# A change to a kernel

A Trainium2 kernel in raw Bass. Each change is traced through the code before it is run; then its result is given, and at the end why.

## The inputs

From the reference program:

~~~python
kernel_name = 'mk_xattn_ffn_d1_seqx_r8_1c531d'
~~~

The reference program's inputs, by name, type and shape:

~~~text
x: float32 [32, 128, 128]
ctx_1024: float32 [32, 128, 128]
L0_ffn_router_w: float32 [16, 128]
L0_ffn_router_bias: float32 [16]
L0_ffn_bank_mag: float32 [16, 128, 256]
L0_ffn_bank_freq: float32 [16, 128, 256]
L0_ffn_bank_phase: float32 [16, 256]
L0_ffn_bank_down: float32 [16, 256, 128]
L0_ffn_norm_w: float32 [128]
~~~

## The kernel

This version passes the check below. Parts that the changes do not touch are left out, as marked.

~~~python
from contextlib import ExitStack
import numpy as np
import concourse.bass as bass
from concourse import mybir
F32 = mybir.dt.float32
BF16 = mybir.dt.bfloat16
I32 = mybir.dt.int32
U32 = mybir.dt.uint32
ALU = mybir.AluOpType
ACT = mybir.ActivationFunctionType
AX = mybir.AxisListType
P = 128
B = 32
HEADS = 16
HEAD = P // HEADS
JH = 4
CHUNKS = 4
CHUNK = P // CHUNKS
GRP = 4
NG = B // GRP
E = 16
H = 256
K = 2
TOK = B * P
ROW = 132
REG = TOK + P
NULL_ROW = E * REG
NT = TOK * K // P + E
TG = 8
PAIRS = TG // 2
NTG = NT // TG
ZEROED = 10
DROP = 1 << 20
LN_EPS, RMS_EPS = 1e-5, 1e-6
TWO_PI = 2 * np.pi
MAGIC = 1.5 * 2.0 ** 23
C_CQ, C_SQ, C_CK, C_SK, C_CAUSAL, C_IDENT, C_BEFORE, C_ONES, C_HEAD, C_SELECT = (P * i for i in range(10))
C_IOTA = 10 * P
C_BASE = C_IOTA + E
C_TILE = C_BASE + E
C_END = C_TILE + NT
def constants():
    c = np.zeros((P, C_END), np.float64)
    pos = np.arange(P)[:, None]
    f = np.arange(P)[None, :]
    head, pair, odd = f // HEAD, (f % HEAD) // 2, f % 2
    gamma = 1.0 - np.exp(np.linspace(np.log(1.0 / 32.0), np.log(1.0 / 512.0), HEADS))[head]
    scale = ((2.0 * pair + 0.4 * HEAD) / (1.4 * HEAD)) ** (pos / 512.0)
    angle = pos / 10000.0 ** (pair / (HEAD // 2))
    sign = np.where(odd == 1, 1.0, -1.0)
    grow, shrink = scale * gamma ** pos, 1.0 / (scale * gamma ** pos)
    c[:, C_CQ:C_CQ + P] = np.cos(angle) * grow
    c[:, C_SQ:C_SQ + P] = np.sin(angle) * sign * grow
    c[:, C_CK:C_CK + P] = np.cos(angle) * shrink
    c[:, C_SK:C_SK + P] = (np.sin(angle) * sign * shrink)[:, np.arange(P) ^ 1]
    c[:, C_CAUSAL:C_CAUSAL + P] = f % CHUNK >= pos % CHUNK
    c[:, C_HEAD:C_HEAD + P] = pos // HEAD == head
    g, ch, d = np.arange(P) // 32, np.arange(P) // HEAD % CHUNKS, np.arange(P) % HEAD
    c[:, C_SELECT:C_SELECT + P] = ((ch[:, None] == g[None, :]) & (g[:, None] == ch[None, :]) & (d[:, None] == d[None, :]))
    c[:, C_IDENT:C_IDENT + P] = f == pos
    c[:, C_BEFORE:C_BEFORE + P] = pos < f
    c[:, C_ONES:C_ONES + P] = 1.0
    c[:, C_IOTA:C_IOTA + E] = np.arange(E)
    c[:, C_BASE:C_BASE + E] = np.arange(E) * REG
    c[:, C_TILE:C_TILE + NT] = np.arange(NT)
    return c.astype(np.float32)
def output_rows():
    s, b, k = np.meshgrid(np.arange(P), np.arange(B), np.arange(K), indexing="ij")
    return np.ascontiguousarray((k * TOK + b * P + s).reshape(P, B * K).astype(np.int32))
def wait(eng, sem, value):
    if not isinstance(value, int) or value > 0:
        eng.wait_ge(sem, value)
def build(nc, x, ctx_in, router_w, router_bias, bank_mag, bank_freq, bank_phase, bank_down, norm_w,
          consts, rows_of, out):
    xg = nc.dram_tensor("routed_rows", (NULL_ROW + P, ROW), F32).ap()
    yg = nc.dram_tensor("expert_outputs", (K * TOK, P), F32).ap()
# ... lines 77 to 80 left out
    with ExitStack() as st:
        def sb(name, cols, dt=F32, parts=P):
            return st.enter_context(nc.sbuf_tensor(name, [parts, cols], dt))
        def sem(name):
            return st.enter_context(nc.semaphore(name))
        cst = sb("cst", C_END)
# ... lines 87 to 91 left out
        ca = sb("ca", B * P)
# ... lines 93 to 105 left out
        qexp, kexp, vexp, kT, qT = ([turned[:, (2 * a + i) * 4 * P:(2 * a + i + 1) * 4 * P] for i in range(2)]
                                    for a in range(5))
# ... lines 108 to 110 left out
        before_v = [masked[:, (8 + 3 * i) * P:(11 + 3 * i) * P] for i in range(2)]
# ... lines 112 to 144 left out
        ps = st.enter_context(nc.psum_tensor("ps", [P, 8, 512], F32))
        SC, P_STATE = [ps[:, i, :] for i in range(2)], ps[:, 2, 0:3 * P]
        PQ, PK = ps[:, 4, :], ps[:, 5, :]
        P_OT, P_X2 = ps[:, 6, 0:P], ps[:, 6, :]
        P_O, P_LG, P_POS, P_CNT = ps[:, 7, 0:P], ps[:, 7, P:P + GRP * E], ps[:, 7, 256:256 + GRP * E], ps[:, 7, 384:384 + E]
        P_XT, P_HT, P_DOWN = [ps[:, 4, 0:2 * P], ps[:, 7, 0:2 * P]], ps[:, 5, :], ps[:, 6, 0:2 * P]
# ... lines 151 to 168 left out
        def wait_apart(eng, *counts):
            for c, v in counts:
                if not isinstance(v, int) or v > 0:
                    eng.wait_ge(c, v)
                    eng.sem_inc(s["waited"], 1)
        def diag(t, outer, dims):
            return bass.AP(tensor=t.tensor, offset=t.offset, ap=[t.ap[0], [P + outer, 4]] + dims)
        def by_head(t):
            return diag(t, HEAD, [[32, 4], [1, HEAD]])
        def by_group_pairs(t):
            return diag(t, 32, [[2, 16], [1, 2]])
        def head_view(a):
            return a.rearrange("p (g j d) -> p j g d", g=4, j=JH)
        def group_pairs(a):
            return a.rearrange("p (g i two) -> p g i two", g=4, two=2)
        def swap(a):
            return a.rearrange("p (i two) -> p i two", two=2)[:, :, ::-1]
        def pairs(a):
            return a.rearrange("p (i two) -> p i two", two=2)
        def batch(t, n, width=P):
            return t[:, bass.ds(n * width, width)]
        def groups_loop(eng, body):
            body(0)
            body(1)
            with eng.Fori(2, NG - 1) as G:
                body(G)
            for G in range(NG - 1, NG + 2):
                body(G)
        def is_in(G, lo, hi):
            return not isinstance(G, int) or lo <= G < hi
        def tiles_loop(eng, body):
            for T in range(4):
                body(T, T % 2)
            with eng.Fori(2, NTG // 2) as u:
                body(u * 2, 0)
                body(u * 2 + 1, 1)
            body(NTG, 0)
            body(NTG + 1, 1)
        def table(eng, t, T, max_val):
            _, values = nc.values_load_multi_w_load_instructions(
                t[0:1, bass.ds(T * TG, TG)], engines=[eng.engine], min_val=0, max_val=max_val,
                skip_runtime_bounds_check_because="the table is made of sums of counts, and capped where it is written")
            return values
        def results_loop(eng, body):
            body(0, 0)
            body(1, 1)
            with eng.Fori(1, NG // 2) as u:
                body(u * 2, 0)
                body(u * 2 + 1, 1)
            body(NG, 0)
            body(NG + 1, 1)
        def t_in(T, lo, hi):
            return not isinstance(T, int) or lo <= T < hi
        block = st.enter_context(nc.Block())
        @block.sync
        def _(sp):
            sp.dma_start(cst[:, :], consts).then_inc(s["consts_in"], 16)
            sp.dma_start(rw[:, :], router_w).then_inc(s["small_in"], 16)
            sp.dma_start(rbias[:, :], router_bias.rearrange("(o e) -> o e", o=1).to_broadcast([P, E])).then_inc(s["small_in"], 16)
            sp.dma_start(nw[:, :], norm_w.rearrange("(o f) -> o f", o=1).to_broadcast([P, P])).then_inc(s["small_in"], 16)
            sp.dma_start(rowid[:, :], rows_of).then_inc(s["small_in"], 16)
            with sp.Fori(0, NG) as g:
                sp.dma_start(batch(xa, g, GRP * P).rearrange("p (b f) -> p b f", b=GRP),
                             x_v[:, bass.ds(g * GRP, GRP), :]).then_inc(s["x_in"], 16)
                sp.dma_start(batch(ca, g, GRP * P).rearrange("p (b f) -> p b f", b=GRP),
                             ctx_v[:, bass.ds(g * GRP, GRP), :]).then_inc(s["ctx_in"], 16)
                wait_apart(sp, (s["x_in"], 16 * g + 16), (s["ctx_in"], 16 * g + 16))
            wmf_v = wmf[:, :].rearrange("d (e m h) -> d e m h", e=E, m=2)
            sp.dma_start(wmf_v[:, :, 0, :], bank_mag.rearrange("e d h -> d e h")).then_inc(s["w_in"], 16)
            sp.dma_start(wmf_v[:, :, 1, :], bank_freq.rearrange("e d h -> d e h")).then_inc(s["freq_in"], 16)
            sp.dma_start(wdn[:, :].rearrange("p (e c d) -> p e c d", e=E, c=2),
                         bank_down.rearrange("e (c p) d -> p e c d", c=2)).then_inc(s["w_in"], 16)
            sp.dma_start(phase[:, :], bank_phase.rearrange("(o e) h -> o (e h)", o=1).to_broadcast([P, E * H])).then_inc(s["phase_in"], 16)
            sp.wait_ge(s["pad_ready"], 2)
            sp.dma_start(xg[NULL_ROW:NULL_ROW + P, :], pad[:, :]).then_inc(s["fills_done"], 16)
            sp.wait_ge(s["tab"], 3)
            with sp.Fori(0, E // TG) as half:
                for row in table(sp, fill_i, half, NULL_ROW - P):
                    sp.dma_start(xg[bass.ds(row, P), :], pad[:, :]).then_inc(s["fills_done"], 16)
            sp.wait_ge(s["tab_ready"], 1)
            sp.wait_ge(s["fills_done"], 16 * (E + 1))
            sp.wait_ge(s["rows_scattered"], 16 * GRP * K * NG)
            def tiles(T, par):
                if not t_in(T, 0, NTG):
                    return
                wait_apart(sp, (s["idx_copied"], T - 1), (s["xt_turned"], PAIRS * (T - 1)))
                for i, base in enumerate(table(sp, tb_i, T, NULL_ROW)):
                    sp.dma_start(xt[par][:, i * ROW:(i + 1) * ROW], xg[bass.ds(base, P), :]).then_inc(xt_in[par], 16)
            tiles_loop(sp, tiles)
            for p in range(PAIRS):
                sp.wait_ge(o_scattered[p], 32 * NTG)
            def load_outputs(g, par):
                if not t_in(g, 0, NG):
                    return
                wait_apart(sp, (o12_in[par], 16 * (g - par)))
                for k, o in enumerate((o1, o2)):
                    sp.dma_start(batch(o, g, GRP * P).rearrange("p (b f) -> p b f", b=GRP),
                                 yg_v[:, k, bass.ds(g * GRP, GRP), :]).then_inc(o12_in[par], 16)
            results_loop(sp, load_outputs)
            with sp.Fori(0, NG) as g:
                wait_apart(sp, (s["out_ready"], g + 1))
                sp.dma_start(out_v[:, bass.ds(g * GRP, GRP), :],
                             batch(o1, g, GRP * P).rearrange("p (b f) -> p b f", b=GRP)).then_inc(s["out_done"], 16)
            sp.wait_ge(s["out_done"], 16 * NG)
        @block.tensor
        def _(pe):
# ... lines 275 to 277 left out
            def turn_qk(m, par):
                pe.wait_ge(s["q_exp"], m + 1)
                wait(pe, s["q_copied"], m)
                for j in range(4):
                    mm = pe.transpose(PQ[:, j * P:(j + 1) * P], qexp[par][:, j * P:(j + 1) * P], identity)
                mm.then_inc(s["q_turned"], 1)
                pe.wait_ge(s["k_exp"], m + 1)
                wait(pe, s["k_copied"], m)
                for g in range(4):
                    mm = pe.transpose(PK[:, g * P:(g + 1) * P], kexp[par][:, g * P:(g + 1) * P], identity)
                mm.then_inc(s["k_turned"], 1)
                pe.wait_ge(s["v_before"], 3 * m + 3)
                wait(pe, s["state_done"], m)
                for g in range(4):
                    mm = pe.matmul(ps[32 * g:32 * g + 32, 2, 0:3 * P], kexp[par][:, g * (P + 32):g * (P + 32) + 32],
                                   before_v[par], start=True, stop=True)
                mm.then_inc(s["state_sum"], 1)
            def scores(n, i):
                par = i % 2
                pe.wait_ge(s["q_copied"], n + 1)
                pe.wait_ge(s["k_copied"], n + 1)
                wait(pe, s["masked_done"], n - 1)
                for g in range(4):
                    for c in range(CHUNKS):
                        rows = slice(c * CHUNK, (c + 1) * CHUNK)
                        mm = pe.matmul(SC[par][rows, g * P:(g + 1) * P],
                                       kT[par][:, g * P + c * CHUNK:g * P + (c + 1) * CHUNK],
                                       qT[i].rearrange("p (j s) -> p j s", j=JH)[:, :, rows], start=True, stop=True)
                mm.then_inc(s["scores_done"], 1)
            def values(n, par, turned_groups):
                pe.wait_ge(s["masked_done"], n + 1)
                pe.wait_ge(s["v_exp"], 4 * n + 4)
                wait(pe, s["ot_copied"], n)
                wait(pe, s["xln_copied"], turned_groups)
                for j in range(JH):
                    for g in range(4):
                        h = slice((4 * g + j) * 32, (4 * g + j + 1) * 32)
                        mm = pe.matmul(P_OT[32 * g:32 * g + 32, j * CHUNK:(j + 1) * CHUNK], vexp[par][:, h], sm[par][:, h],
                                       start=True, stop=True)
                mm.then_inc(s["av_done"], 1)
            def outputs(n, i, lg_groups, pos_groups):
                pe.wait_ge(s["ot_copied"], n + 1)
                pe.wait_ge(s["state_done"], n + 1)
                wait(pe, s["x2_done"], n)
                wait(pe, s["lg_done"], lg_groups)
                wait(pe, s["posb_done"], pos_groups)
                for j in range(JH):
                    for c in range(1, CHUNKS):
                        pe.matmul(head_view(P_O[c * CHUNK:(c + 1) * CHUNK, :])[:, j],
                                  qT[i][:, j * P + c * CHUNK:j * P + (c + 1) * CHUNK],
                                  head_view(state[i][:, (c - 1) * P:c * P])[:, j], start=True, stop=False)
                    for c in range(CHUNKS):
                        mm = pe.matmul(head_view(P_O[c * CHUNK:(c + 1) * CHUNK, :])[:, j], oT[:, j * CHUNK:(j + 1) * CHUNK],
                                       cst[:, C_SELECT + c * CHUNK:C_SELECT + (c + 1) * CHUNK], start=(c == 0), stop=True)
                mm.then_inc(s["o_turned"], 1)
            def turn_xln(R):
                pe.wait_ge(s["xln_done"], GRP * R + GRP)
                wait(pe, s["ot_copied"], GRP * R + 6 if not isinstance(R, int) else min(GRP * R + 6, B))
                for b in range(GRP):
                    mm = pe.transpose(P_X2[:, b * P:(b + 1) * P], xln[:, b * P:(b + 1) * P], identity)
                mm.then_inc(s["xln_turned"], 1)
            def logits(R):
                pe.wait_ge(s["xln_copied"], R + 1)
                pe.wait_ge(s["x2_done"], GRP * R + 6 if not isinstance(R, int) else min(GRP * R + 6, B))
                for b in range(GRP):
                    mm = pe.matmul(P_LG[:, b * E:(b + 1) * E], xlnT[:, b * P:(b + 1) * P], rwT[:, :], start=True, stop=True)
                mm.then_inc(s["logits_done"], 1)
            def positions(R):
                pe.wait_ge(s["sel_done"], R + 1)
                pe.wait_ge(s["macc_copied"], R + 1)
                pe.wait_ge(s["x2_done"], GRP * R + 8 if not isinstance(R, int) else min(GRP * R + 8, B))
                pe.matmul(P_POS, before_b[:, :], msel[:, :], start=True, stop=False)
                for b in range(GRP - 1):
                    pe.matmul(P_POS[:, (b + 1) * E:].rearrange("p (b e) -> p b e", e=E), ones_b[:, :],
                              msel[:, b * E:(b + 1) * E].unsqueeze(1).to_broadcast([P, GRP - 1 - b, E]), start=False, stop=False)
                pe.matmul(P_POS.rearrange("p (b e) -> p b e", e=E), ones_b[:, :],
                          macc_b[:, :].unsqueeze(1).to_broadcast([P, GRP, E]), start=False, stop=True).then_inc(s["pos_done"], 1)
            pe.wait_ge(s["rw_copied"], 1)
            turn_qk(0, 0)
            def body(G):
                for i in range(GRP):
                    n = GRP * G + i
                    if is_in(G, 0, NG):
                        scores(n, i)
                    if i == 3 and is_in(G, 1, NG + 1):
                        turn_xln(G - 1)
                    if is_in(G, 0, NG) and not (isinstance(G, int) and n + 1 >= B):
                        turn_qk(n + 1, (i + 1) % 2)
                    if not isinstance(G, int) or 0 <= n - 2 < B:
                        outputs(n - 2, (i - 2) % 4, G - 1, G - 1 if i >= 2 else G - 2)
                    if not isinstance(G, int) or 0 <= n - 1 < B:
                        values(n - 1, (i + 1) % 2, G if i == 3 else G - 1)
                    if i == 3 and is_in(G, 1, NG + 1):
                        logits(G - 1)
                    if i == 1 and is_in(G, 2, NG + 2):
                        positions(G - 2)
            groups_loop(pe, body)
            pe.wait_ge(s["macc_copied"], NG + 1)
            pe.matmul(P_CNT, ones_b[:, :], macc_b[:, :], start=True, stop=True).then_inc(s["cnt_done"], 1)
            pe.wait_ge(s["w_in"], 32)
            pe.wait_ge(s["freq_scaled"], 1)
            pe.wait_ge(s["tab_ready"], 1)
            def turn_x(T, par, p):
                m = PAIRS * T + p
                wait(pe, s["xt_copied"], m - 1)
                for i in range(2):
                    t = 2 * p + i
                    mm = pe.transpose(P_XT[p % 2][:, i * P:(i + 1) * P], xt[par][:, t * ROW:t * ROW + P], identity)
                mm.then_inc(s["xt_turned"], 1)
            def turn_h(m, q):
                pe.wait_ge(s["hid_done"], m + 1)
                wait(pe, s["h_copied"], m)
                for c in range(4):
                    mm = pe.transpose(P_HT[:, c * P:(c + 1) * P], hb[q][:, c * P:(c + 1) * P], identity)
                mm.then_inc(s["h_turned"], 1)
            def mag_freq(m, q, experts):
                wait(pe, s["tanh_done"], m - 1)
                wait(pe, s["abs_done"], m - 1)
                wait(pe, s["relu_done"], 2 * (m - 1))
                pe.wait_ge(s["xt_copied"], m + 1)
                for i, e in enumerate(experts):
                    for c in range(2):
                        mm = pe.matmul(ps[:, 2 * q + c, i * H:(i + 1) * H], xtT[q][:, i * P:(i + 1) * P],
                                       wmf[:, bass.ds(e * (2 * H) + c * H, H)], start=True, stop=True)
                mm.then_inc(s["mf_done"], 1)
            def down(m, q, experts):
                pe.wait_ge(s["h_copied"], m + 1)
                wait(pe, s["o_copied"], m)
                for i, e in enumerate(experts):
                    for c in range(2):
                        mm = pe.matmul(P_DOWN[:, i * P:(i + 1) * P], hT[q][:, (2 * i + c) * P:(2 * i + c + 1) * P],
                                       wdn[:, bass.ds(e * (2 * P) + c * P, P)], start=(c == 0), stop=(c == 1))
                mm.then_inc(s["down_done"], 1)
# ... lines 411 to 432 left out
        def _(act):
            act.wait_ge(s["rw_turned"], 1)
            act.copy(rwT[:, :], P_LG[:, 0:E]).then_inc(s["rw_copied"], 1)
            def take_qk(m, i):
                par = i % 2
                act.wait_ge(s["q_turned"], m + 1)
                wait(act, s["scores_done"], m - 1)
                act.copy(qT[i][:, :], PQ).then_inc(s["q_copied"], 1)
                act.wait_ge(s["k_turned"], m + 1)
                act.copy(kT[par][:, :], PK).then_inc(s["k_copied"], 1)
            def expand_v(m, g, par):
                wait_apart(act, (s["ctx_in"], 16 * g + 16), (s["av_done"], m - 1))
                for c in range(CHUNKS):
                    rows = slice(c * CHUNK, (c + 1) * CHUNK)
                    act.copy(vexp[par][rows, :].rearrange("p (h c d) -> p h c d", c=CHUNKS, d=HEAD)[:, :, c, :],
                             batch(ca, m)[rows, :].rearrange("p (h d) -> p h d", d=HEAD)).then_inc(s["v_exp"], 1)
            def earlier_v(m, g, par):
                wait_apart(act, (s["ctx_in"], 16 * g + 16), (s["state_sum"], m - 1))
                for c in range(1, CHUNKS):
                    act.copy(before_v[par][0:c * CHUNK, (c - 1) * P:c * P],
                             batch(ca, m)[0:c * CHUNK, :]).then_inc(s["v_before"], 1)
            def normalise_q(m, g, i):
                if i == 0:
                    act.wait_ge(s["ln1_shift"], g + 1)
                wait(act, s["q_mul"], 2 * (m - 1))
                act.activation(xn[i % 2][:, :], batch(xa, m), ACT.Identity, scale=rstd1[:, bass.ds(m, 1)],
                               bias=shift1[:, bass.ds(m, 1)]).then_inc(s["xn_done"], 1)
            def normalise(R):
                act.wait_ge(s["ln2_shift"], R + 1)
                wait(act, s["row_copied"], K * R)
                for b in range(GRP):
                    n = GRP * R + b
                    act.activation(xln[:, b * P:(b + 1) * P], batch(xa, n), ACT.Identity, scale=rstd2[:, bass.ds(n, 1)],
                                   bias=shift2[:, bass.ds(n, 1)]).then_inc(s["xln_done"], 1)
            def copy_rows(R):
                wait(act, s["rows_scattered"], 16 * GRP * K * R)
                act.wait_ge(s["xln_done"], GRP * R + GRP)
                rows = rowb[:, :].rearrange("p (b k w) -> p b k w", b=GRP, k=K)
                for k in range(K):
                    act.copy(rows[:, :, k, 0:P], xln[:, :].rearrange("p (b f) -> p b f", b=GRP)).then_inc(s["row_copied"], 1)
            act.wait_ge(s["zero_ready"], ZEROED)
            for i in range(2):
                earlier_v(i, 0, i)
                normalise_q(i, 0, i)
            take_qk(0, 0)
            expand_v(0, 0, 0)
            def body(G):
                for i in range(GRP):
                    n = GRP * G + i
                    more = is_in(G, 0, NG) and not (isinstance(G, int) and n + 1 >= B)
                    if is_in(G, 0, NG) and not (isinstance(G, int) and n + 2 >= B):
                        normalise_q(n + 2, G + (i + 2) // GRP, (i + 2) % GRP)
                    if i == 1 and is_in(G, 2, NG + 2):
                        copy_rows(G - 2)
                    if more:
                        take_qk(n + 1, (i + 1) % 4)
                    if i == 3 and is_in(G, 1, NG + 1):
                        act.wait_ge(s["xln_turned"], G)
                        wait(act, s["logits_done"], G - 1)
                        act.copy(xlnT[:, :], P_X2).then_inc(s["xln_copied"], 1)
                    if not isinstance(G, int) or 0 <= n - 1 < B:
                        act.wait_ge(s["av_done"], n)
                        wait(act, s["o_turned"], n - 1)
                        act.copy(oT[:, :], P_OT).then_inc(s["ot_copied"], 1)
                    if more:
                        expand_v(n + 1, G + (i + 1) // GRP, (i + 1) % 2)
                    if is_in(G, 0, NG) and not (isinstance(G, int) and n + 2 >= B):
                        earlier_v(n + 2, G + (i + 2) // GRP, i % 2)
                    if i == 2 and is_in(G, 1, NG + 1):
                        normalise(G - 1)
            groups_loop(act, body)
            act.wait_ge(s["freq_in"], 16)
            freqs = wmf[:, :].rearrange("d (e m h) -> d e m h", e=E, m=2)[:, :, 1, :]
            act.activation(freqs, freqs, ACT.Copy, scale=float(1 / TWO_PI)).then_inc(s["freq_scaled"], 1)
            act.wait_ge(s["phase_in"], 16)
            act.activation(phase[:, :], phase[:, :], ACT.Copy, scale=float(1 / TWO_PI),
                           bias=float((0.1 + np.pi / 2) / TWO_PI)).then_inc(s["phase_ready"], 1)
            act.wait_ge(s["wdiff"], 1)
            act.activation(wtmp[:, :], wtmp[:, :], ACT.Exp).then_inc(s["wexp"], 1)
            def sine(T, par, p):
                m = PAIRS * T + p
                cols = slice(p * 2 * H, (p + 1) * 2 * H)
                act.wait_ge(s["theta_done"], m + 1)
                act.activation(rr[par][:, cols], rr[par][:, cols], ACT.Sin, scale=float(-TWO_PI)).then_inc(s["sin_done"], 1)
            def take_outputs(T, p):
                act.wait_ge(s["down_done"], PAIRS * T + p + 1)
                wait(act, o_scattered[p], 32 * T)
                act.copy(ob[:, 2 * p * P:(2 * p + 2) * P], P_DOWN).then_inc(s["o_copied"], 1)
            def tiles(T, par):
                act.preload_act_table_set("silu_and_others")
                for p in range(PAIRS):
# ... lines 524 to 528 left out
                    if t_in(T, 2, NTG + 2):
                        act.wait_ge(s["h_turned"], PAIRS * (T - 2) + p + 1)
                        wait(act, s["down_done"], PAIRS * (T - 2) + p - 1)
                        act.copy(hT[q][:, :], P_HT).then_inc(s["h_copied"], 1)
                    if t_in(T, 0, NTG):
                        act.wait_ge(s["mf_done"], PAIRS * T + p + 1)
# ... lines 535 to 548 left out
            def results(g, par):
                if t_in(g, 0, NG):
                    act.wait_ge(o12_in[par], 16 * (g - par) + 32)
                    for b in range(GRP):
                        n = g * GRP + b
                        act.activation(batch(o1, n), batch(o1, n), ACT.Copy, scale=wk[:, bass.ds(n, 1)]).then_inc(s["y1_done"], 1)
                if t_in(g, 1, NG + 1):
                    for b in range(GRP):
                        n = (g - 1) * GRP + b
                        act.wait_ge(s["y2_done"], n + 1)
                        act.activation(batch(o2, n), batch(o1, n), ACT.Square,
                                       accum_out=ss[:, bass.ds(n, 1)]).then_inc(s["sq_done"], 1)
            results_loop(act, results)
        @block.vector
        def _(dve):
# ... lines 564 to 571 left out
            dve.wait_ge(s["consts_in"], 16)
            dve.tensor_copy(before_b[:, :], cst[:, C_BEFORE:C_BEFORE + P]).then_inc(s["tables_ready"], 1)
            dve.tensor_copy(ones_b[:, :], cst[:, C_ONES:C_ONES + P]).then_inc(s["tables_ready"], 1)
            def stats(xs, stt_, mv, ve, names, count):
                for b in range(GRP):
                    dve.bn_stats(stt_[:, 6 * b:6 * b + 6], xs(b)).then_inc(s[names[0]], 1)
                for b in range(GRP):
                    wait_apart(dve, (s[names[0]], GRP * count + b + 1))
                    dve.bn_aggr(mv[:, 2 * b:2 * b + 2], stt_[:, 6 * b:6 * b + 6]).then_inc(s[names[1]], 1)
                dve.wait_ge(s[names[1]], GRP * count + GRP)
                dve.tensor_scalar(ve[:, :], mv[:, 1:2 * GRP:2], LN_EPS, None, ALU.add).then_inc(s[names[2]], 1)
            def stats1(g):
                dve.wait_ge(s["x_in"], 16 * g + 16)
                stats(lambda b: batch(xa, GRP * g + b), st1, mv1, ve1, ["ln1_stats", "ln1_mv", "ln1_var"], g)
            def shift(mv, rstd, rstd_sem, shifts, shift_sem, g):
                dve.wait_ge(rstd_sem, g + 1)
                dve.scalar_tensor_tensor(out=batch(shifts, g, GRP), in0=mv[:, 0:2 * GRP:2], scalar=-1.0,
                                         in1=batch(rstd, g, GRP), op0=ALU.mult, op1=ALU.mult).then_inc(shift_sem, 1)
            def shift_1(g):
                shift(mv1, rstd1, s["ln1_rstd"], shift1, s["ln1_shift"], g)
            def shift_2(g):
                shift(mv2, rstd2, s["ln2_rstd"], shift2, s["ln2_shift"], g)
            def rotate_q(m, i):
                wait(dve, s["q_exp"], m)
                dve.wait_ge(s["xn_done"], m + 1)
                dve.tensor_tensor(q1[:, :], xn[i % 2][:, :], cst[:, C_CQ:C_CQ + P], ALU.mult).then_inc(s["q_mul"], 1)
                dve.tensor_tensor(pairs(q2[:, :]), swap(xn[i % 2][:, :]), pairs(cst[:, C_SQ:C_SQ + P]), ALU.mult).then_inc(s["q_mul"], 1)
                dve.wait_ge(s["q_mul"], 2 * m + 2)
                wait(dve, s["q_turned"], m - 1)
                dve.tensor_tensor(by_head(qexp[i % 2]), head_view(q1[:, :]), head_view(q2[:, :]), ALU.add).then_inc(s["q_exp"], 1)
            stats1(0)
            shift_1(0)
            dve.wait_ge(s["zero_ready"], ZEROED)
            for i in range(2):
                rotate_q(i, i)
            def mask(n, par):
                wait(dve, s["av_done"], n - 1)
                dve.wait_ge(s["scores_done"], n + 1)
                dve.tensor_tensor(sm[par].rearrange("p (g js) -> p g js", g=4), SC[par].rearrange("p (g js) -> p g js", g=4),
                                  cst[:, C_CAUSAL:C_CAUSAL + P].unsqueeze(1).to_broadcast([P, 4, P]),
                                  ALU.mult).then_inc(s["masked_done"], 1)
            def take_state(m, i):
                dve.wait_ge(s["state_sum"], m + 1)
                dve.tensor_tensor(state[i].rearrange("p (c f) -> p c f", f=P), P_STATE.rearrange("p (c f) -> p c f", f=P),
                                  cst[:, C_HEAD:C_HEAD + P].unsqueeze(1).to_broadcast([P, CHUNKS - 1, P]),
                                  ALU.mult).then_inc(s["state_done"], 1)
            def add_attention(n):
                dve.wait_ge(s["o_turned"], n + 1)
                dve.tensor_tensor(batch(xa, n), batch(xa, n), P_O, ALU.add).then_inc(s["x2_done"], 1)
            def stats2(R):
                dve.wait_ge(s["x2_done"], GRP * R + GRP)
                stats(lambda b: batch(xa, GRP * R + b), st2, mv2, ve2, ["ln2_stats", "ln2_mv", "ln2_var"], R)
            lg3 = lg[:, :].rearrange("p (b e) -> p b e", b=GRP)
# ... lines 625 to 630 left out
            base = cst[:, C_BASE:C_BASE + E].unsqueeze(1)
            def take_logits(R):
                dve.wait_ge(s["logits_done"], R + 1)
                dve.tensor_tensor(lg3, P_LG.rearrange("p (b e) -> p b e", b=GRP),
                                  rbias[:, :].unsqueeze(1).to_broadcast([P, GRP, E]), ALU.add).then_inc(s["lg_done"], 1)
            def choose(R):
                wait_apart(dve, (s["lg_done"], R + 1))
                for b in range(GRP):
                    dve.max(mx3[:, b, :], lg3[:, b, :]).then_inc(s["max_done"], 1)
                for b in range(GRP):
                    wait_apart(dve, (s["max_done"], GRP * R + b + 1))
                    dve.max_index(mi3[:, b, :], mx3[:, b, :], lg3[:, b, :]).then_inc(s["maxi_done"], 1)
                dve.wait_ge(s["maxi_done"], GRP * R + GRP)
                dve.tensor_copy(ixf[:, :].rearrange("p (b k) -> p b k", k=K), mi3[:, :, 0:K]).then_inc(s["ixf_done"], 1)
                dve.tensor_copy(batch(v12, R, GRP * K).rearrange("p (b k) -> p b k", k=K), mx3[:, :, 0:K]).then_inc(s["v12_done"], 1)
                dve.wait_ge(s["ixf_done"], R + 1)
                dve.tensor_tensor(oh4, iota.to_broadcast([P, GRP, K, E]),
                                  ixf[:, :].rearrange("p (b k) -> p b k", k=K).unsqueeze(3).to_broadcast([P, GRP, K, E]),
                                  ALU.is_equal).then_inc(s["oh_done"], 1)
                dve.wait_ge(s["oh_done"], R + 1)
                dve.tensor_tensor(msel3, oh4[:, :, 0, :], oh4[:, :, 1, :], ALU.add).then_inc(s["sel_done"], 1)
            def take_positions(R):
                dve.wait_ge(s["pos_done"], R + 1)
                dve.tensor_tensor(posb3, P_POS.rearrange("p (b e) -> p b e", b=GRP), base.to_broadcast([P, GRP, E]),
                                  ALU.add).then_inc(s["posb_done"], 1)
            def place(R):
                dve.tensor_reduce(msum[:, :], msel3.rearrange("p b e -> p e b"), AX.X, ALU.add).then_inc(s["msum_done"], 1)
                dve.wait_ge(s["posb_done"], R + 1)
                dve.tensor_tensor(prod[:, :].rearrange("p (b k e) -> p b k e", b=GRP, k=K), oh4,
                                  posb3.unsqueeze(2).to_broadcast([P, GRP, K, E]), ALU.mult).then_inc(s["prod_done"], 1)
                dve.wait_ge(s["msum_done"], R + 1)
                dve.wait_ge(s["macc_done"], R + 1)
# ... lines 663 to 670 left out
                dve.tensor_copy(rowb[:, :].rearrange("p (c w) -> p c w", w=ROW)[:, :, P].bitcast(I32),
                                batch(rowid, R, GRP * K)).then_inc(s["row_id"], 1)
            take_state(0, 0)
            def body(G):
                for i in range(GRP):
                    n = GRP * G + i
                    if i == 0 and is_in(G, 2, NG + 2):
                        take_logits(G - 2)
                    if i == 2 and is_in(G, 2, NG + 2):
                        take_positions(G - 2)
                    if i == 2 and is_in(G, 0, NG - 1):
                        shift_1(G + 1)
                    if is_in(G, 0, NG):
                        mask(n, i % 2)
                        if not (isinstance(G, int) and n + 2 >= B):
                            rotate_q(n + 2, i)
                        if not (isinstance(G, int) and n + 1 >= B):
                            take_state(n + 1, (i + 1) % 4)
                    if i == 2 and is_in(G, 1, NG + 1):
                        shift_2(G - 1)
                    if not isinstance(G, int) or 0 <= n - 2 < B:
                        add_attention(n - 2)
                    if i == 0 and is_in(G, 2, NG + 2):
                        choose(G - 2)
                    if i == 1:
                        if is_in(G, 0, NG - 1):
                            stats1(G + 1)
                        if is_in(G, 1, NG + 1):
                            stats2(G - 1)
                    if i == 2 and is_in(G, 2, NG + 2):
                        place(G - 2)
            groups_loop(dve, body)
            done = [0]
            def step(ins):
                done[0] += 1
                ins.then_inc(s["tab"], 1)
                dve.wait_ge(s["tab"], done[0])
# ... lines 708 to 735 left out
            step(dve.reciprocal(wk[:, 0:B], wk[:, B:2 * B]))
            dve.tensor_tensor(wk[:, B:2 * B], wtmp[:, :], wk[:, 0:B], ALU.mult).then_inc(s["wk_done"], 1)
            dve.wait_ge(s["phase_ready"], 1)
            dve.wait_ge(s["tab_ready"], 1)
            def hidden(m, par, p):
                cols = slice(p * 2 * H, (p + 1) * 2 * H)
                dve.wait_ge(s["sin_done"], m + 1)
                wait(dve, s["h_turned"], m - 1)
                dve.tensor_tensor(hb[p % 2][:, :], th[par][:, cols], rr[par][:, cols], ALU.mult).then_inc(s["hid_done"], 1)
            def whole_turns_off(T, par, p):
                cols = slice(p * 2 * H, (p + 1) * 2 * H)
                dve.wait_ge(s["turns_done"], PAIRS * T + p + 1)
                dve.scalar_tensor_tensor(out=rr[par][:, cols], in0=turn[p % 2][:, :], scalar=-float(MAGIC),
                                         in1=rr[par][:, cols], op0=ALU.add,
                                         op1=ALU.subtract).then_inc(s["theta_done"], 1)
            def take_x(m, q):
                dve.wait_ge(s["xt_turned"], m + 1)
                wait(dve, s["mf_done"], m - 1)
                dve.tensor_copy(xtT[q][:, :], P_XT[q]).then_inc(s["xt_copied"], 1)
            def tiles(T, par):
# ... lines 756 to 761 left out
                for p in range(PAIRS):
# ... lines 763 to 780 left out
                    if middle:
                        dve.wait_ge(s["ln_done"], T)
                        dve.wait_ge(s["relu_done"], 2 * (PAIRS * (T - 1) + p) + 2)
                        dve.scalar_tensor_tensor(out=rr[1 - par][:, cols], in0=ex[1 - par][:, cols],
                                                 scalar=float(1 / TWO_PI), in1=rr[1 - par][:, cols],
                                                 op0=ALU.mult, op1=ALU.add).then_inc(s["theta_sum"], 1)
                    if p and middle:
                        whole_turns_off(T - 1, 1 - par, p - 1)
# ... lines 789 to 792 left out
            def results(g, par):
                if t_in(g, 0, NG):
                    dve.wait_ge(o12_in[par], 16 * (g - par) + 32)
                    for b in range(GRP):
                        n = g * GRP + b
                        dve.wait_ge(s["y1_done"], n + 1)
                        dve.scalar_tensor_tensor(out=batch(o1, n), in0=batch(o2, n), scalar=wk[:, bass.ds(B + n, 1)],
                                                 in1=batch(o1, n), op0=ALU.mult, op1=ALU.add).then_inc(s["y2_done"], 1)
                if t_in(g, 1, NG + 1):
                    dve.wait_ge(s["sq_done"], GRP * g)
                    dve.tensor_scalar(batch(sse, g - 1, GRP), batch(ss, g - 1, GRP),
                                      1.0 / P, RMS_EPS, ALU.mult, ALU.add).then_inc(s["rms_var"], 1)
                if t_in(g, 2, NG + 2):
                    dve.wait_ge(s["rms_done"], g - 1)
                    for b in range(GRP):
                        n = (g - 2) * GRP + b
                        dve.scalar_tensor_tensor(out=batch(o1, n), in0=batch(o1, n), scalar=rs3[:, bass.ds(n, 1)],
                                                 in1=nw[:, :], op0=ALU.mult, op1=ALU.mult).then_inc(s["yn_done"], 1)
            results_loop(dve, results)
        @block.gpsimd
        def _(pool):
            for t in kexp + vexp + before_v:
                pool.memset(t, 0.0).then_inc(s["zero_ready"], 1)
            pool.memset(halfneg[:, :], -0.5).then_inc(s["pow_ready"], 1)
            pool.wait_ge(s["pow_ready"], 1)
            pool.wait_ge(s["consts_in"], 16)
            def root(var_sem, rstd_sem, out_, in_, count):
                pool.wait_ge(var_sem, count + 1)
                pool.tensor_tensor(out_, in_, halfneg[:, 0:GRP], ALU.pow).then_inc(rstd_sem, 1)
            def rotate_k(m, g, par):
                pool.wait_ge(s["ctx_in"], 16 * g + 16)
                wait(pool, s["k_exp"], m)
                pool.tensor_tensor(k1[:, :], batch(ca, m), cst[:, C_CK:C_CK + P], ALU.mult).then_inc(s["k_mul"], 1)
                pool.tensor_tensor(k2[:, :], batch(ca, m), cst[:, C_SK:C_SK + P], ALU.mult).then_inc(s["k_mul"], 1)
                pool.wait_ge(s["k_mul"], 2 * m + 2)
                wait(pool, s["state_sum"], m - 1)
                pool.tensor_tensor(by_group_pairs(kexp[par]), group_pairs(k1[:, :]), group_pairs(k2[:, :])[:, :, :, ::-1],
                                   ALU.add).then_inc(s["k_exp"], 1)
            def scatter(R, first, last):
                if first == 0:
                    wait_apart(pool, (s["slot_done"], R + 1), (s["row_copied"], K * R + K), (s["row_id"], R + 1))
                for c in range(first, last):
                    pool.indirect_dma_start(xg, bass.IndirectOffsetOnAxis(ap=sli[:, c:c + 1], axis=0),
                                            rowb[:, c * ROW:(c + 1) * ROW], None,
                                            bounds_check=NULL_ROW - 1, oob_is_err=False).then_inc(s["rows_scattered"], 16)
            pool.wait_ge(s["zero_ready"], ZEROED)
            root(s["ln1_var"], s["ln1_rstd"], batch(rstd1, 0, GRP), ve1[:, :], 0)
            for i in range(2):
                rotate_k(i, 0, i)
            def body(G):
                for i in range(GRP):
                    n = GRP * G + i
                    if is_in(G, 0, NG) and not (isinstance(G, int) and n + 2 >= B):
                        rotate_k(n + 2, G + (i + 2) // GRP, i % 2)
                    if i == 1:
                        if is_in(G, 0, NG - 1):
                            root(s["ln1_var"], s["ln1_rstd"], batch(rstd1, G + 1, GRP), ve1[:, :], G + 1)
                        if is_in(G, 1, NG + 1):
                            root(s["ln2_var"], s["ln2_rstd"], batch(rstd2, G - 1, GRP), ve2[:, :], G - 1)
                    if is_in(G, 2, NG + 2):
                        if i == 2:
                            scatter(G - 2, 0, 4)
                        if i == 3:
                            scatter(G - 2, 4, 8)
            groups_loop(pool, body)
            def scatter_outputs(T, par, p):
                wait_apart(pool, (s["o_copied"], PAIRS * T + p + 1))
                for t in (2 * p, 2 * p + 1):
                    pool.indirect_dma_start(yg, bass.IndirectOffsetOnAxis(ap=oid[par][:, t:t + 1], axis=0),
                                            ob[:, t * P:(t + 1) * P], None,
                                            bounds_check=K * TOK - 1, oob_is_err=False).then_inc(o_scattered[p], 16)
            def tiles(T, par):
                for p in range(PAIRS):
                    if t_in(T, 1, NTG + 1):
                        m = PAIRS * (T - 1) + p
                        wait_apart(pool, (s["theta_sum"], m + 1), (s["theta_done"], m - 1))
                        pool.tensor_scalar(turn[p % 2][:, :], rr[1 - par][:, p * 2 * H:(p + 1) * 2 * H], 1.0, float(MAGIC),
                                           ALU.mult, ALU.add).then_inc(s["turns_done"], 1)
                    if p and t_in(T, 2, NTG + 2):
                        scatter_outputs(T - 2, par, p - 1)
# ... lines 873 to 879 left out
            def results(g, par):
                if t_in(g, 1, NG + 1):
                    root(s["rms_var"], s["rms_done"], batch(rs3, g - 1, GRP), batch(sse, g - 1, GRP), g - 1)
                if t_in(g, 2, NG + 2):
                    pool.wait_ge(s["yn_done"], GRP * (g - 1))
                    pool.tensor_tensor(batch(o1, g - 2, GRP * P), batch(o1, g - 2, GRP * P), batch(xa, g - 2, GRP * P),
                                       ALU.add).then_inc(s["out_ready"], 1)
            results_loop(pool, results)
_INS = ["x", "ctx_1024", "L0_ffn_router_w", "L0_ffn_router_bias", "L0_ffn_bank_mag", "L0_ffn_bank_freq",
        "L0_ffn_bank_phase", "L0_ffn_bank_down", "L0_ffn_norm_w"]
def kernel(**inputs):
# ... lines 891 to 896 left out
    values = [(name, _np.ascontiguousarray(inputs[name])) for name in _INS]
    values += [("consts", constants()), ("rows_of", output_rows())]
    for name, a in values:
        arrays[f"in_{name}"] = a
        args.append(nc.dram_tensor(f"in_{name}", a.shape, _mybir.dt.from_np(a.dtype), kind="ExternalInput").ap())
    args.append(nc.dram_tensor("out_0", (B, P, P), _mybir.dt.float32, kind="ExternalOutput").ap())
# ... lines 903 to 906 left out
~~~

## The check

Each version is built for the chip and then run in the instruction-level simulator with its race detector on. The run must end, and the outputs must be finite and agree with the reference within bounds. A version can fail by a data race, a semaphore race, a deadlock, NaN or inf, wrong values, a read of memory that it has not written, or a refusal by the build. The simulator fills memory that was never written with NaN and refuses most reads of bytes that still belong to an earlier tile. The race detector takes semaphore waits and drains, with what follows from them, as order. Queue order serves between TensorE's matmuls and transposes, except in the row-tile case below; on another engine it does not order a compute instruction's write after an earlier compute instruction's read, whatever the distance. It also counts as data races, when nothing orders them, two engines on one PSUM bank and 32-partition quadrant, reads included; two matmuls from different row tiles of one tiling mode into one bank and quadrant; and two Pool instructions in which different Q7 cores both read or both write the same 16 partitions, the cores being counted from each operand's start partition. A wait on an engine's compute instruction covers its earlier compute instructions. Most reads of SBUF or PSUM bytes last written under another tensor's name are refused, padding included.

## Change 1, to the kernel above

~~~diff
--- before.py
+++ after.py
@@ -29,7 +29,7 @@
 TG = 8
 PAIRS = TG // 2
 NTG = NT // TG
-ZEROED = 10
+ZEROED = 8
 DROP = 1 << 20
 LN_EPS, RMS_EPS = 1e-5, 1e-6
 TWO_PI = 2 * np.pi
@@ -38,7 +38,8 @@
 C_IOTA = 10 * P
 C_BASE = C_IOTA + E
 C_TILE = C_BASE + E
-C_END = C_TILE + NT
+C_EARLIER = C_TILE + NT
+C_END = C_EARLIER + CHUNKS - 1
 def constants():
     c = np.zeros((P, C_END), np.float64)
     pos = np.arange(P)[:, None]
@@ -63,6 +64,7 @@
     c[:, C_IOTA:C_IOTA + E] = np.arange(E)
     c[:, C_BASE:C_BASE + E] = np.arange(E) * REG
     c[:, C_TILE:C_TILE + NT] = np.arange(NT)
+    c[:, C_EARLIER:C_END] = pos < CHUNK * np.arange(1, CHUNKS)
     return c.astype(np.float32)
 def output_rows():
     s, b, k = np.meshgrid(np.arange(P), np.arange(B), np.arange(K), indexing="ij")
@@ -286,7 +288,7 @@
                 for g in range(4):
                     mm = pe.transpose(PK[:, g * P:(g + 1) * P], kexp[par][:, g * P:(g + 1) * P], identity)
                 mm.then_inc(s["k_turned"], 1)
-                pe.wait_ge(s["v_before"], 3 * m + 3)
+                pe.wait_ge(s["v_before"], m + 1)
                 wait(pe, s["state_done"], m)
                 for g in range(4):
                     mm = pe.matmul(ps[32 * g:32 * g + 32, 2, 0:3 * P], kexp[par][:, g * (P + 32):g * (P + 32) + 32],
@@ -332,13 +334,13 @@
                 mm.then_inc(s["o_turned"], 1)
             def turn_xln(R):
                 pe.wait_ge(s["xln_done"], GRP * R + GRP)
-                wait(pe, s["ot_copied"], GRP * R + 6 if not isinstance(R, int) else min(GRP * R + 6, B))
+                wait(pe, s["ot_copied"], GRP * R + 7 if not isinstance(R, int) else min(GRP * R + 7, B))
                 for b in range(GRP):
                     mm = pe.transpose(P_X2[:, b * P:(b + 1) * P], xln[:, b * P:(b + 1) * P], identity)
                 mm.then_inc(s["xln_turned"], 1)
             def logits(R):
                 pe.wait_ge(s["xln_copied"], R + 1)
-                pe.wait_ge(s["x2_done"], GRP * R + 6 if not isinstance(R, int) else min(GRP * R + 6, B))
+                pe.wait_ge(s["x2_done"], GRP * R + 7 if not isinstance(R, int) else min(GRP * R + 7, B))
                 for b in range(GRP):
                     mm = pe.matmul(P_LG[:, b * E:(b + 1) * E], xlnT[:, b * P:(b + 1) * P], rwT[:, :], start=True, stop=True)
                 mm.then_inc(s["logits_done"], 1)
@@ -359,18 +361,18 @@
                     n = GRP * G + i
                     if is_in(G, 0, NG):
                         scores(n, i)
+                    if is_in(G, 0, NG) and not (isinstance(G, int) and n + 1 >= B):
+                        turn_qk(n + 1, (i + 1) % 2)
+                    if i == 2 and is_in(G, 2, NG + 2):
+                        positions(G - 2)
+                    if not isinstance(G, int) or 0 <= n - 2 < B:
+                        outputs(n - 2, (i - 2) % 4, G - 1 if i >= 1 else G - 2, G - 1 if i >= 2 else G - 2)
+                    if not isinstance(G, int) or 0 <= n - 1 < B:
+                        values(n - 1, (i + 1) % 2, G - 1)
                     if i == 3 and is_in(G, 1, NG + 1):
                         turn_xln(G - 1)
-                    if is_in(G, 0, NG) and not (isinstance(G, int) and n + 1 >= B):
-                        turn_qk(n + 1, (i + 1) % 2)
-                    if not isinstance(G, int) or 0 <= n - 2 < B:
-                        outputs(n - 2, (i - 2) % 4, G - 1, G - 1 if i >= 2 else G - 2)
-                    if not isinstance(G, int) or 0 <= n - 1 < B:
-                        values(n - 1, (i + 1) % 2, G if i == 3 else G - 1)
-                    if i == 3 and is_in(G, 1, NG + 1):
-                        logits(G - 1)
-                    if i == 1 and is_in(G, 2, NG + 2):
-                        positions(G - 2)
+                    if i == 0 and is_in(G, 2, NG + 2):
+                        logits(G - 2)
             groups_loop(pe, body)
             pe.wait_ge(s["macc_copied"], NG + 1)
             pe.matmul(P_CNT, ones_b[:, :], macc_b[:, :], start=True, stop=True).then_inc(s["cnt_done"], 1)
@@ -446,11 +448,6 @@
                     rows = slice(c * CHUNK, (c + 1) * CHUNK)
                     act.copy(vexp[par][rows, :].rearrange("p (h c d) -> p h c d", c=CHUNKS, d=HEAD)[:, :, c, :],
                              batch(ca, m)[rows, :].rearrange("p (h d) -> p h d", d=HEAD)).then_inc(s["v_exp"], 1)
-            def earlier_v(m, g, par):
-                wait_apart(act, (s["ctx_in"], 16 * g + 16), (s["state_sum"], m - 1))
-                for c in range(1, CHUNKS):
-                    act.copy(before_v[par][0:c * CHUNK, (c - 1) * P:c * P],
-                             batch(ca, m)[0:c * CHUNK, :]).then_inc(s["v_before"], 1)
             def normalise_q(m, g, i):
                 if i == 0:
                     act.wait_ge(s["ln1_shift"], g + 1)
@@ -472,7 +469,6 @@
                     act.copy(rows[:, :, k, 0:P], xln[:, :].rearrange("p (b f) -> p b f", b=GRP)).then_inc(s["row_copied"], 1)
             act.wait_ge(s["zero_ready"], ZEROED)
             for i in range(2):
-                earlier_v(i, 0, i)
                 normalise_q(i, 0, i)
             take_qk(0, 0)
             expand_v(0, 0, 0)
@@ -486,9 +482,9 @@
                         copy_rows(G - 2)
                     if more:
                         take_qk(n + 1, (i + 1) % 4)
-                    if i == 3 and is_in(G, 1, NG + 1):
-                        act.wait_ge(s["xln_turned"], G)
-                        wait(act, s["logits_done"], G - 1)
+                    if i == 0 and is_in(G, 2, NG + 2):
+                        act.wait_ge(s["xln_turned"], G - 1)
+                        wait(act, s["logits_done"], G - 2)
                         act.copy(xlnT[:, :], P_X2).then_inc(s["xln_copied"], 1)
                     if not isinstance(G, int) or 0 <= n - 1 < B:
                         act.wait_ge(s["av_done"], n)
@@ -496,8 +492,6 @@
                         act.copy(oT[:, :], P_OT).then_inc(s["ot_copied"], 1)
                     if more:
                         expand_v(n + 1, G + (i + 1) // GRP, (i + 1) % 2)
-                    if is_in(G, 0, NG) and not (isinstance(G, int) and n + 2 >= B):
-                        earlier_v(n + 2, G + (i + 2) // GRP, i % 2)
                     if i == 2 and is_in(G, 1, NG + 1):
                         normalise(G - 1)
             groups_loop(act, body)
@@ -599,10 +593,18 @@
                 dve.wait_ge(s["q_mul"], 2 * m + 2)
                 wait(dve, s["q_turned"], m - 1)
                 dve.tensor_tensor(by_head(qexp[i % 2]), head_view(q1[:, :]), head_view(q2[:, :]), ALU.add).then_inc(s["q_exp"], 1)
+            def earlier_v(m, g, par):
+                dve.wait_ge(s["ctx_in"], 16 * g + 16)
+                wait(dve, s["state_sum"], m - 1)
+                dve.tensor_tensor(before_v[par].rearrange("p (c f) -> p c f", f=P),
+                                  batch(ca, m).unsqueeze(1).to_broadcast([P, CHUNKS - 1, P]),
+                                  cst[:, C_EARLIER:C_EARLIER + CHUNKS - 1].unsqueeze(2).to_broadcast([P, CHUNKS - 1, P]),
+                                  ALU.mult).then_inc(s["v_before"], 1)
             stats1(0)
             shift_1(0)
             dve.wait_ge(s["zero_ready"], ZEROED)
             for i in range(2):
+                earlier_v(i, 0, i)
                 rotate_q(i, i)
             def mask(n, par):
                 wait(dve, s["av_done"], n - 1)
@@ -674,25 +676,25 @@
             def body(G):
                 for i in range(GRP):
                     n = GRP * G + i
-                    if i == 0 and is_in(G, 2, NG + 2):
-                        take_logits(G - 2)
-                    if i == 2 and is_in(G, 2, NG + 2):
-                        take_positions(G - 2)
                     if i == 2 and is_in(G, 0, NG - 1):
                         shift_1(G + 1)
                     if is_in(G, 0, NG):
                         mask(n, i % 2)
                         if not (isinstance(G, int) and n + 2 >= B):
                             rotate_q(n + 2, i)
+                            earlier_v(n + 2, G + (i + 2) // GRP, i % 2)
                         if not (isinstance(G, int) and n + 1 >= B):
                             take_state(n + 1, (i + 1) % 4)
+                    if i == 2 and is_in(G, 2, NG + 2):
+                        take_positions(G - 2)
                     if i == 2 and is_in(G, 1, NG + 1):
                         shift_2(G - 1)
                     if not isinstance(G, int) or 0 <= n - 2 < B:
                         add_attention(n - 2)
-                    if i == 0 and is_in(G, 2, NG + 2):
-                        choose(G - 2)
                     if i == 1:
+                        if is_in(G, 2, NG + 2):
+                            take_logits(G - 2)
+                            choose(G - 2)
                         if is_in(G, 0, NG - 1):
                             stats1(G + 1)
                         if is_in(G, 1, NG + 1):
@@ -811,7 +813,7 @@
             results_loop(dve, results)
         @block.gpsimd
         def _(pool):
-            for t in kexp + vexp + before_v:
+            for t in kexp + vexp:
                 pool.memset(t, 0.0).then_inc(s["zero_ready"], 1)
             pool.memset(halfneg[:, :], -0.5).then_inc(s["pow_ready"], 1)
             pool.wait_ge(s["pow_ready"], 1)
~~~

### Trace

1. Hunks in order.
 - `ZEROED` goes 10 to 8: threshold on `zero_ready`.
 - `C_EARLIER`, `C_END`, `constants()`: three more columns in `cst`, holding `pos < CHUNK * c` for c = 1..3.
 - `turn_qk`: `v_before` threshold goes from 3m+3 to m+1.
 - `turn_xln`: `ot_copied` threshold +6 becomes +7. `logits`: `x2_done` threshold +6 becomes +7.
 - PE body: `positions` moves to i=2 before `outputs`; `turn_xln` moves after `values`; `logits(G-2)` moves to i=0 of the next group. `outputs` gets `G - 1 if i >= 1 else G - 2` for `lg_done`; `values` gets `G - 1` for `xln_copied`. Banks 6 and 7.
 - ACT: `earlier_v` removed; the `xlnT` copy moves to i=0 with G-1 and G-2.
 - DVE: new `earlier_v` writing `before_v`; `take_positions` moves after `take_state`; `take_logits` and `choose` move to i=1, after `add_attention`.
 - Pool: memsets of `before_v` dropped.

2. Zeroing count. The Pool loop drops from six memsets to four, so `zero_ready` loses two increments. The old total of 10 implies four increments in left-out code, and 10 - 2 = 8. The new `earlier_v` writes all 3*P columns on all 128 partitions, because the mask supplies the zeros, so the dropped memset of `before_v` is not needed. `ZEROED = 8` fits.

3. Is the new mask right? The old copy put rows 0..32c-1 of `ca` in column block c-1. The new columns are 1 for pos < 32, 64 and 96. Shapes: out [P,3,128], in0 broadcast over dim 1, in1 [P,3] broadcast over the last dim. Both SBUF inputs start at partition 0. `cst` grows by 12 bytes per partition and is filled by the same DMA, behind `consts_in`. Values and operands agree with the old result.

4. `before_v` ordering. `earlier_v(m)` waits `state_sum` at m-1, so the matmul of m-2, the last reader of that slot, is complete. `ctx_in` at 16g+16 is safe because SP waits after each load. PE waits `v_before` at m+1, with one increment per m. First trips: `earlier_v(0)` and `earlier_v(1)` precede `take_state(0)`, so `turn_qk(0)` gets its value. Middle trip, DVE at n: `earlier_v(n+2)` needs `state_sum` n+1, given by `turn_qk(n)`, issued by PE at n-1, whose inputs DVE issued at n-2. No cycle there.

5. Waits removed from ACT with the old `earlier_v`: `ctx_in` and `state_sum`. `expand_v` has its own `ctx_in`. Rewriting `qT[i]` at m needs `outputs(m-4)` finished; the `o_turned` wait before the earlier `oT` copy (iteration m-2, threshold m-3) covers it.

6. Bank 6. At (G,3), `values(4G+2)` precedes `turn_xln(G-1)`, which waits `ot_copied` at 4(G-1)+7 = 4G+3, covering the copy of index 4G+2. At (G+1,0), `values(4G+3)` waits `xln_copied` at G, given by the ACT copy at (G+1,0), which ACT issues before its own `av_done` wait. That copy waits `xln_turned` at G and `logits_done` at G-1, both from PE work issued earlier. Last: G=8, `turn_xln(7)` waits min(35, 32) = 32. `normalise(G-1)` at (G,2) overwrites `xln` after ACT waited `xln_turned` at G-1. Bank 6 holds.

7. Bank 7, writers first: `P_O` by `outputs`, `P_LG` by `logits`, `P_POS` by `positions`, all read by DVE. The Trainium skill says two engines must be kept apart per bank and quadrant, so the waits matter. `logits(G-2)` at (G,0) follows `outputs(4G-2)` and waits `x2_done` at 4G-1, so `add_attention(4G-2)` is over. For G=9 the threshold is 32. The last `positions(6)` before it is read by `take_positions(6)`, which DVE issues before `shift_2(7)`; `ln2_shift`, then `xln_done`, then `turn_xln(7)` carry that order to PE. No collision appears.

8. Does the new `lg_done` threshold agree with the new place of `take_logits`? PE at (G,1), n = 4G+1, runs `outputs(n - 2, (i - 2) % 4, G - 1 if i >= 1 else G - 2, ...)`. This is `outputs(4G-1)` with `wait(pe, s["lg_done"], lg_groups)`, threshold G-1. Each `take_logits` adds one, so G-1 requires `take_logits(G-2)`.
 DVE at (G,1) runs, in order: `mask`, `rotate_q`, `earlier_v`, `take_state`, then `add_attention(n - 2)`, then `if i == 1:` with `take_logits(G - 2)`. `add_attention(4G-1)` begins with `dve.wait_ge(s["o_turned"], n + 1)`, threshold 4G. `o_turned` reaches 4G only when `outputs(4G-1)` finishes.

9. Real numbers.
 - G=0, i=1: n-2 = -1, so no `outputs`.
 - G=1, i=1: `outputs(3)` has threshold 0, which `wait` skips; `add_attention(3)` gets `o_turned` 4.
 - G=2, i=0 (first trip of the Fori): `outputs(6)` has threshold 0; `logits(0)` runs once `x2_done` is 7, which `add_attention(6)` supplies.
 - G=2, i=1, n=9: PE reaches `outputs(7)` and waits `lg_done >= 1`. DVE reaches `add_attention(7)` and waits `o_turned >= 8`. `take_logits(0)`, the first increment of `lg_done`, sits behind that wait on DVE; the eighth `o_turned` increment sits behind PE's wait.

10. Could anything else break the ring? The only printed increment of `lg_done` is in `take_logits`, and the only one of `o_turned` is in `outputs`. In the earlier version `take_logits(G-2)` stood at i=0 before `add_attention`, so threshold G-1 was met ahead of it. A hidden extra increment would be at odds with `choose`, which waits exactly R+1. Symbolic G gives the same expressions, since `is_in` is true there. DVE stops in order at its wait, and so does PE; neither can step past it.

11. Remaining places. `positions(G-2)` at (G,2) waits `x2_done` at 4G, supplied by `add_attention(4G-1)` at (G,1); `take_positions` comes before `add_attention(4G)`, in agreement with `outputs(4G)` waiting `posb_done` at G-1. So the positions pair is consistent, and only the logits pair is crossed. `kernel`, `place`, `results` and `tiles` are partly left out; the ring does not depend on them.

12. Weighing. The new `before_v` writer and banks 6 and 7 show no fault. The ring between `outputs(7)` on PE and `add_attention(7)` on DVE is certain on every schedule and is reached at G=2, before any output exists. The forecast is that the run stops in a deadlock at the second element of group 2.

Verdict before the run: it deadlocks (chance of passing: 3 in 100).

### Result

The version deadlocked.

~~~text
DeadlockException: Deadlock detected!
simulate(): machine quiescent with 5 timeline(s) still parked — deadlock:
  Core 0: PE waits for DVE, DVE waits for PE.
  The program has branches, so an instruction said to be still to come may never run.
  Core 0: PE is stuck at I-1449 (EventSemaphore, just before kernel.py:328): lg_done (Sem147) is 0 and must be >= 1. DVE I-5730 (TensorTensor, kernel.py:636) would add 1, but comes 3 instructions after I-8625, where DVE is stuck; 3 more instructions would add to it.
  Core 0: DVE is stuck at I-8625 (FusedRegOps, just before kernel.py:622): o_turned (Sem141) is 7 and must be >= 8. PE I-1369 (Matmult, kernel.py:332) adds 1 on each pass of its loop, and PE is stuck in that loop at I-1449; 9 more instructions would add to it.
  Core 0: ACT is stuck at I-4488 (EventSemaphore, just before kernel.py:492): av_done (Sem139) is 8 and must be >= 9. PE I-1395 (Matmult, kernel.py:317) adds 1 on each pass of its loop, and PE is stuck in that loop at I-1449; 8 more instructions would add to it.
  Core 0: PL is stuck at I-8734 (FusedRegOps, just before kernel.py:823): ln1_var (Sem116) is 3 and must be >= 4. DVE I-5832 (TensorScalarPtr, kernel.py:576) would add 1, but comes 44 instructions after I-8625, where DVE is stuck.
  Core 0: SP is stuck at I-96 (RegisterMove, just before kernel.py:210): tab (Sem166) is 0 and must be >= 3. DVE I-6218 (TensorCopy, kernel.py:711) would add 1, but comes 252 instructions after I-8625, where DVE is stuck; 19 more instructions would add to it.
~~~

## Trying a fix

Steps 8 and 9 already found this ring: PE before `outputs(7)` needs `lg_done` 1, DVE in `add_attention(7)` needs `o_turned` 8. The `i >= 1` threshold is the fault; `take_logits` follows that wait, so only `outputs` at i = 2 and later may require it.

~~~diff
--- before.py
+++ after.py
@@ -367,5 +367,5 @@
                         positions(G - 2)
                     if not isinstance(G, int) or 0 <= n - 2 < B:
-                        outputs(n - 2, (i - 2) % 4, G - 1 if i >= 1 else G - 2, G - 1 if i >= 2 else G - 2)
+                        outputs(n - 2, (i - 2) % 4, G - 1 if i >= 2 else G - 2, G - 1 if i >= 2 else G - 2)
                     if not isinstance(G, int) or 0 <= n - 1 < B:
                         values(n - 1, (i + 1) % 2, G - 1)
~~~

`outputs(4G-1)` then needs only `take_logits(G-3)`, so the ring opens. Bank 7 stays ordered: `take_logits(G-2)` follows `add_attention(4G-1)`, which waits for those outputs, and `positions(G-2)` waits `sel_done`. New risk: the outputs' starts clear written-bits beside unread logits, but not their data, and nothing accumulates there. A second fault hidden behind group 2, perhaps in left-out lines, remains possible; the printed waits suggest a pass. Chance of passing: 88 in 100.

The patched version passed the check.

The run confirms that the ring between `outputs` and `add_attention` is gone, and that all groups end without a race or wrong values; the patched version was not run on a chip. The patch cures the fault: `outputs(4G-1)` no longer asks for a `take_logits` placed behind its own consumer. It adds no wait, removes no order that bank 7 needs, and keeps every move of the change. The result does not single out the clearing of written-bits beside unread logits, but the values agree.

## Why change 1 failed

A wait may ask only for an increment that can come without the waiting instruction; on in-order engines, waits standing in front of that increment count too. This comes from the code and the message. Before the change, `take_logits` stood at i == 0, ahead of every `add_attention` of its group. A chip would hang too: the Trainium skill's page "Debugging Trainium Hangs" names unsatisfiable semaphore waits as a cause (not run).

The trace in hindsight. The forecast was right, by the real cause; steps 8 and 9 decided it. One aside is false: step 11 counts `results` among the parts partly left out, though every `results` is printed whole; the ring does not depend on it. Step 2 inferred four `zero_ready` increments from left-out code; the run got past that wait into group 2, which settles that 8 is reachable. Step 10's doubt about a hidden `lg_done` increment is settled for this run, since the semaphore stood at 0. The bank 6 and 7 orders of steps 6 and 7 for later groups were not reached in the failing version; the patched version keeps those lines and passed, with `outputs(4G-1)` now ordered before `take_logits(G-2)` by the `o_turned` wait.

To carry over. When the place of an increment is moved on one engine, or the threshold of a wait for it is changed on another, list what now stands before that increment on its own queue. Check that no wait ahead of it needs, directly or through other engines, the instruction that waits for that increment or anything queued behind that instruction.
